# A change to a kernel

A Trainium2 kernel in raw Bass. Each change is traced through the code before it is run; then its result is given, and at the end why.

## The inputs

From the reference program:

~~~python
kernel_name = 'mk_conv_attn_hybrid_d2_conv_nchw128_r4_524494'
~~~

The reference program's inputs, by name, type and shape:

~~~text
x: float32 [8, 32, 16, 16]
L0_conv_w_off: float32 [18, 32, 3, 3]
L0_conv_b_off: float32 [18]
L0_conv_w_dcn: float32 [32, 32, 3, 3]
L1_attn_v_matrix: float32 [4, 8, 1, 32, 32]
L1_attn_q_matrix: float32 [4, 8, 1, 32, 32]
L1_ffn_gate_w: float32 [16, 32]
L1_ffn_gate_b: float32 [16]
L1_ffn_weight1: float32 [16, 33, 128]
L1_ffn_weight2: float32 [16, 129, 32]
~~~

## The kernel

This version passes the check below. Parts that the changes do not touch are left out, as marked.

~~~python
from contextlib import ExitStack
import numpy as np
import concourse.bass as bass
from concourse import mybir
F32 = mybir.dt.float32
ACT = mybir.ActivationFunctionType
ALU = mybir.AluOpType
AX = mybir.AxisListType
B, C, H, W = 8, 32, 16, 16
T = H * W
TAPS, KS = 9, 3
LAYERS, HEADS = 4, 8
E, HID, TOPK = 16, 128, 8
EPS = 1e-5
P = 128
GB = P // C
G = B // GB
HALVES = T // P
HR = H // HALVES
BR = 2
BP = BR * W
QB = HR // BR
WR = 4
WP = WR * W
OC = 2 * TAPS
PAIRS = GB
PN = G * PAIRS
CHUNKS = H - 2 * WR + 1
D = WR + W
HB = 4
RING = 3
def first_row(j, ky):
    return min(max(BR * j - 2 + ky, 0), H - WR)
def constants():
    p = np.arange(P)
    img, ch = p // C, p % C
    t = {}
    t["identity"] = np.eye(P)
    t["same_image"] = (img[:, None] == img[None, :])
    r, col = p // W, p % W
    k = np.arange(TAPS)
    x = col[:, None] + (k % KS - 1)[None]
    t["dx_base"] = x[:, :, None] - np.arange(W)
    y = r[:, None, None] + HR * np.arange(HALVES)[None, :, None] + (k // KS - 1)[None, None]
    low = np.array([[[first_row((HR * h + i) // BR, q // KS) for q in k] for h in range(HALVES)] for i in r])
    t["dy_base"] = (y - low)[..., None] - np.arange(WR)
    t["dy_all"] = y[:, 0, :, None] - np.arange(H)
    t["ones"] = np.ones((P, 1))
    t["first_identity"] = (p[:, None] == ch[None, :])
    t["center"] = (img[:, None] == img[None, :]) * ((ch[:, None] == ch[None, :]) - 1.0 / C)
    t["spread"] = (ch[:, None] == ch[None, :])
    t["image_expert"] = np.tile(img[:, None] == np.arange(GB), (1, E))
    t["quarter_expert"] = (img[:, None] == np.arange(E) % GB)
    t["own_image"] = (p % B)[:, None] == np.arange(B)
    t["expert_columns"] = np.zeros((P, P))
    t["expert_columns"][:E] = np.arange(E)[:, None] == (p // B)[None]
    return {n: np.ascontiguousarray(a.reshape(P, -1).astype(np.float32)) for n, a in t.items()}
FIRST = ("identity", "dx_base", "dy_base")
def build(nc, ap):
    consts = constants()
    first_w = sum(consts[n].shape[1] for n in FIRST)
    all_w = sum(a.shape[1] for a in consts.values())
    with ExitStack() as ctx:
        def sb(name, shape):
            return ctx.enter_context(nc.sbuf_tensor(name, shape, F32))
        def sem(name):
            return ctx.enter_context(nc.semaphore(name))
        table = sb("table", [P, all_w])
        at = {}
# ... lines 70 to 73 left out
        ident = at["identity"]
        same_image3 = at["same_image"].rearrange("p (b c) -> p b c", b=GB)
        x_in = [sb(f"x_in{g}", [P, T]) for g in range(G)]
        w_off = sb("w_off", [P, TAPS, GB * OC])
        b_off = sb("b_off", [GB * OC, 1])
        w_c = sb("w_c", [KS * C, KS, C])
        q_t = sb("q_t", [P, LAYERS, HEADS * C])
        v_d = sb("v_d", [P, LAYERS, HEADS, P])
# ... lines 82 to 90 left out
        gn_mv = sb("gn_mv", [P, G, 2])
        gn_r = sb("gn_r", [P, G, 6])
        gn_pad = [sb(f"gn_pad{g}", [P, H + 2, W + 2]) for g in range(G)]
        gn_x = [sb(f"gn_x{g}", [P, T]) for g in range(G)]
        off_s = sb("off_s", [GB * OC, G * HALVES, P])
        gn_t = [sb(f"gn_t{g}", [P, CHUNKS, P]) for g in range(G)]
        off_t = [sb(f"off_t{g}", [P, HALVES, GB * OC]) for g in range(G)]
        near_max = sb("near_max", [P, G])
        near_n = sb("near_n", [P, 1])
        is_far = ctx.enter_context(nc.sbuf_tensor("is_far", [1, 1], mybir.dt.int32))
# ... lines 101 to 103 left out
        samp = [sb(f"samp{g}", [KS * C, GB, KS, T]) for g in range(G)]
# ... lines 105 to 130 left out
        hid_d = sb("hid_d", [P, 4, 4 * 5 * B])
        ex_d = sb("ex_d", [P, B, C])
        y = [sb(f"y{g}", [P, T]) for g in range(G)]
        bank = [ctx.enter_context(nc.psum_tensor(f"bank{i}", [P, 512], F32)) for i in range(8)]
        ring = bank[:RING]
        smp_ps = bank[3:6]
        conv_ps = bank[6]
        off_cs = [bank[3], bank[4], bank[3], bank[4]]
        off_ps = [bank[5], bank[6], bank[7], bank[6]]
        tok_ps = [bank[7], bank[6]]
        chain_ps = [bank[1], bank[4]]
        ch_ps = [bank[2], bank[3]]
# ... lines 143 to 146 left out
        warm_ps = bank[7]
        s = {n: sem(n) for n in (
            "x0_in", "x1_in", "tab0_in", "tab1_in", "woff_in", "wk_in", "q_in", "vd_in", "ffn_in",
            "warm_set", "hid_set", "eps_set", "pad_set", "gn_var", "gn_std", "pad_done", "flat_done", "off_mm", "off_copy", "off_tr",
            "off_done", "dist", "abs", "hat", "near_max", "near_n", "near_mm", "near_done", "prod", "ring_mm", "evac",
            "smp_mm", "smp0_done", "smp1_done", "co_mm", "x1_done",
            "lg_mm", "top_done", "prob_done", "route_done", "rt_mm", "rt_done",
            "pl_mm", "pl_done", "sp_mm", "sp_done", "hid_mm", "hid_done", "ex_mm", "ex_done",
            "y_mm", "y0_done", "y1_done", "out_done", "vector_op", "act_table")}
# ... lines 156 to 158 left out
                  "move_mm", "move_done", "next_mm", "att_mm", "x2_done"):
            s[n] = [sem(f"{n}{g}") for g in range(G)]
        block = ctx.enter_context(nc.Block())
        BEFORE_WINDOWS = 2
        LEAD = 2
        def ring_use(n):
            return KS * (n + 1) + (KS if n >= BEFORE_WINDOWS else 0)
        WINDOW_USE = (0, KS * (BEFORE_WINDOWS + 1))
        @block.sync
        def _(sp):
            sp.dma_start(x_in[0][:], ap["x"][0]).then_inc(s["x0_in"], 16)
            sp.dma_start(table[:, :first_w], ap["table"][:, :first_w]).then_inc(s["tab0_in"], 16)
            sp.dma_start(b_off[:], ap["b_off"]).then_inc(s["woff_in"], 16)
            sp.dma_start(x_in[1][:], ap["x"][1]).then_inc(s["x1_in"], 16)
            sp.dma_start(table[:, first_w:], ap["table"][:, first_w:]).then_inc(s["tab1_in"], 16)
# ... lines 174 to 185 left out
        FFN_IN = 16 * 6
        @block.gpsimd
        def _(pool):
            pool.memset(warm[:], 0.0).then_inc(s["warm_set"], 1)
            pool.memset(eps[:], EPS).then_inc(s["eps_set"], 1)
            for g in range(G):
                pool.memset(gn_pad[g][:], 0.0).then_inc(s["pad_set"], 1)
            pool.memset(hid_d[:], 0.0).then_inc(s["hid_set"], 1)
        @block.vector
        def _(dve):
            own = {"sem": s["vector_op"], "n": 0}
            def link(ins):
                own["n"] += 1
                ins.then_inc(own["sem"], 1)
                dve.wait_ge(own["sem"], own["n"])
            def issue(ins):
                own["n"] += 1
                ins.then_inc(own["sem"], 1)
                return own["n"]
            def inverse_root(v, q, root_done, n, root, tmp, r, final):
                link(dve.reciprocal(q, v))
                dve.wait_ge(root_done, n)
                squared = issue(dve.scalar_tensor_tensor(out=tmp, in0=root, scalar=-0.5, in1=root, op0=ALU.mult,
                                                         op1=ALU.mult))
                issue(dve.tensor_tensor(r, root, q, ALU.mult))
                dve.wait_ge(own["sem"], squared)
                link(dve.tensor_tensor(tmp, tmp, q, ALU.mult))
                link(dve.scalar_tensor_tensor(out=final, in0=tmp, scalar=1.5, in1=r, op0=ALU.add, op1=ALU.mult))
            def group_norm(g):
                dve.wait_ge(s["x0_in"] if g == 0 else s["x1_in"], 16)
                link(dve.bn_stats(gn_stats[:, g, :], x_in[g][:]))
                r = gn_r
                dve.bn_aggr(gn_mv[:, g, :], gn_stats[:, g, :]).then_inc(s["gn_var"], 1)
                dve.wait_ge(s["gn_var"], g + 1)
                link(dve.tensor_scalar(r[:, g, 0:1], gn_mv[:, g, 1:2], EPS, None, ALU.add))
                inverse_root(r[:, g, 0:1], r[:, g, 2:3], s["gn_std"], g + 1, r[:, g, 1:2], r[:, g, 3:4], r[:, g, 5:6],
                             r[:, g, 4:5])
                dve.wait_ge(s["pad_set"], g + 1)
                dve.tensor_scalar(gn_pad[g][:, 1:H + 1, 1:W + 1], x_in[g][:].rearrange("p (h w) -> p h w", h=H),
                                  gn_mv[:, g, 0:1], r[:, g, 4:5], ALU.subtract, ALU.mult).then_inc(s["pad_done"], 1)
            def distance(g, h, off):
                o = off.rearrange("p (u a) -> p u a", a=2)
                d = hat[g][:, h].rearrange("p (b k) q -> p b k q", b=GB)
                for a, part, base in ((1, slice(WR, D), at["dx_base"]),
                                      (0, slice(0, WR), at["dy_base"][:, h * TAPS * WR:(h + 1) * TAPS * WR])):
                    n = part.stop - part.start
                    dve.tensor_tensor(
                        d[:, :, :, part],
                        base.rearrange("p (k q) -> p k q", k=TAPS).unsqueeze(1).broadcast_to([P, GB, TAPS, n]),
                        o[:, :, a].rearrange("p (b k) -> p b k", b=GB).unsqueeze(3).broadcast_to([P, GB, TAPS, n]),
                        ALU.add).then_inc(s["dist"], 1)
            def hat_values(g, h):
                if g == 0:
                    dve.wait_ge(s["abs"], h + 1)
                else:
                    dve.wait_ge(s["dist"], 2 * (HALVES + h + 1))
                    link(dve.scalar_tensor_tensor(out=hat[g][:, h], in0=hat[g][:, h], scalar=-1.0, in1=hat[g][:, h],
                                                  op0=ALU.mult, op1=ALU.max))
                dve.tensor_scalar(hat[g][:, h], hat[g][:, h], 1.0, 1.0, ALU.min, ALU.subtract).then_inc(s["hat"], 1)
            def largest(g):
                dve.wait_ge(s["off_done"], HALVES * (g + 1))
                dve.tensor_reduce(near_max[:, g:g + 1],
                                  off_t[g][:].rearrange("p h (u a) -> p (h u) a", a=2)[:, :, 0], AX.X, ALU.max,
                                  apply_absolute_value=True).then_inc(s["near_max"], 1)
            def count_near():
                dve.wait_ge(s["near_max"], G)
                dve.tensor_scalar(near_max[:], near_max[:], 1.0, 0.0, ALU.is_le, ALU.add,
                                  accum_out=near_n[:]).then_inc(s["near_n"], 1)
            def decide():
                dve.wait_ge(s["near_mm"], 1)
                dve.tensor_scalar(is_far[:], bank[7][0:1, 0:1], float(G * P), None,
                                  ALU.is_lt).then_inc(s["near_done"], 1)
            def product(n, h):
                g, b = divmod(n, PAIRS)
                if n >= HB:
                    dve.wait_ge(s["ring_mm"], ring_use(n - HB) + KS)
                dve.wait_ge(s["hat"], g * HALVES + h + 1)
                v = hat[g][:, h, b * TAPS:(b + 1) * TAPS, :]
                dve.tensor_tensor(hats[:, n % HB, :, h * WP:(h + 1) * WP].rearrange("p k (r q) -> p k r q", r=WR),
                                  v[:, :, 0:WR].unsqueeze(3).broadcast_to([P, TAPS, WR, W]),
                                  v[:, :, WR:D].unsqueeze(2).broadcast_to([P, TAPS, WR, W]),
                                  ALU.mult).then_inc(s["prod"], 1)
            def sampled(n):
                g, b = divmod(n, PAIRS)
                dve.wait_ge(s["smp_mm"], n + 1)
                dve.tensor_copy(samp[g][:, b, :, P:2 * P],
                                smp_ps[(2 * n + 1) % 3][0:KS * C, 0:KS * P].rearrange("p (k t) -> p k t", k=KS)
                                ).then_inc(s["smp1_done"], 1)
            def x1_sum(g, q):
                dve.wait_ge(q["co_mm"], g + 1)
                dve.tensor_tensor(x1[g][:], conv_ps[:, 0:T], x_in[g][:], ALU.add).then_inc(q["x1_done"], 1)
            def far_hats(g, h):
                o = off_t[g][:, h].rearrange("p (u a) -> p u a", a=2)[:, :, 0]
# ... lines 279 to 296 left out
            def far_convolve(g):
                for h in range(HALVES):
                    if g or h:
                        dve.wait_ge(far["prod"], (g * HALVES + h) * GB * KS)
                    far_hats(g, h)
                    for b in range(GB):
                        for ky in range(KS):
                            far_product(g, h, b, ky)
                x1_sum(g, far)
            seg = lambda a: a.rearrange("p (s c) -> p s c", c=C)
            def ln_variance(n, g):
                st = lambda k: ln_s[:, n, k, g, :]
                dve.wait_ge(s["ln_sq"][g], n + 1)
                dve.tensor_reduce(st(1), seg(ln_sq[g][:]), AX.X, ALU.add).then_inc(s["ln_var"][g], 1)
            def ln_scale(n, g):
                st = lambda k: ln_s[:, n, k, g, :]
                dve.wait_ge(s["ln_var"][g], n + 1)
                link(dve.tensor_scalar(st(2), st(1), 1.0 / C, EPS, ALU.mult, ALU.add))
                inverse_root(st(2), st(4), s["ln_std"][g], n + 1, st(3), st(5), st(0), st(6))
                dve.tensor_tensor(seg(z_t[n][g][:].rearrange("p h q -> p (h q)")), seg(tok_ps[g][:, 0:T]),
                                  st(6).unsqueeze(2).broadcast_to([P, 2 * GB, C]), ALU.mult).then_inc(s["zt_done"][g], 1)
            def gram_start(g):
                dve.wait_ge(s["gram_mm"][g], 1)
                dve.tensor_tensor(gram[g][:], tok_ps[g][:, 0:P], at["same_image"], ALU.mult).then_inc(s["gram_done"][g], 1)
            def chain_part(l, g):
                dve.wait_ge(s["part_mm"][g], l + 1)
                dve.scalar_tensor_tensor(out=part[g][:], in0=chain_ps[g][:, 0:P], scalar=1.0 / (T * HEADS),
                                         in1=at["first_identity"], op0=ALU.mult, op1=ALU.add).then_inc(s["part_done"][g], 1)
            def chain_step(l, g):
                dve.wait_ge(s["step_mm"][g], l + 1)
                dve.tensor_tensor(step[g][:], chain_ps[g][:, P:2 * P], at["same_image"],
                                  ALU.mult).then_inc(s["step_done"][g], 1)
            def chain_gram(l, g):
                dve.wait_ge(s["ga_mm"][g], l + 1)
                dve.tensor_tensor(ga[g][:], rep_ps[g][:, P:2 * P], at["same_image"],
                                  ALU.mult).then_inc(s["ga_done"][g], 1)
            def chain_next(l, g):
                dve.wait_ge(s["next_mm"][g], l + 1)
                dve.tensor_copy(gram[g][:], chain_ps[g][:, 2 * P:3 * P]).then_inc(s["gram_done"][g], 1)
            def x2_sum(g):
                dve.wait_ge(s["att_mm"][g], 1)
                dve.tensor_tensor(x2[g][:], ch_ps[g][:, 0:T], x1[g][:], ALU.add).then_inc(s["x2_done"][g], 1)
            def experts():
# ... lines 340 to 357 left out
                dve.tensor_tensor(pool_e[:].rearrange("p e (g b) -> p g e b", g=G),
                                  bank[5][:, 0:P].rearrange("p (g n) -> p g n", g=G)
                                  .rearrange("p g (e b) -> p g e b", e=E),
                                  at["quarter_expert"].unsqueeze(1).unsqueeze(3).broadcast_to([P, G, E, GB]),
                                  ALU.mult).then_inc(s["sp_done"], 1)
                dve.wait_ge(s["ex_mm"], 1)
                for g in range(G):
                    b = slice(g * GB, (g + 1) * GB)
                    dve.tensor_tensor(ex_d[:, b], bank[7][:, 0:C].unsqueeze(1).broadcast_to([P, GB, C]),
                                      at["own_image"][:, b].unsqueeze(2).broadcast_to([P, GB, C]),
                                      ALU.mult).then_inc(s["ex_done"], 1)
                dve.wait_ge(s["y_mm"], 1)
                dve.tensor_copy(y[0][:], ch_ps[0][:, 0:T]).then_inc(s["y0_done"], 1)
            for g in range(G):
                group_norm(g)
            dve.wait_ge(s["tab0_in"], 16)
            for h in range(HALVES):
                dve.wait_ge(s["off_tr"], h + 1)
                distance(0, h, off_ps[h][:, 0:GB * OC])
            for h in range(HALVES):
                hat_values(0, h)
                product(0, h)
            for n in range(1, PAIRS):
                for h in range(HALVES):
                    product(n, h)
            for h in range(HALVES):
                dve.wait_ge(s["off_tr"], HALVES + h + 1)
                distance(1, h, off_ps[HALVES + h][:, 0:GB * OC])
            for h in range(HALVES):
                hat_values(1, h)
            for g in range(G):
                largest(g)
            count_near()
            for n in range(HB, PN):
                sampled(n - HB)
                for h in range(HALVES):
                    product(n, h)
                if n == PN - 2:
                    decide()
            dve.wait_ge(s["near_done"], 1)
            far_flag = dve.value_load(is_far[0:1, 0:1], min_val=0, max_val=1)
            x1_sum(0, s)
# ... lines 400 to 454 left out
        def _(act):
            act.dma_start(w_off[:], ap["w_off"]).then_inc(s["woff_in"], 16)
            act.wait_ge(s["eps_set"], 1)
            act.activation(prob[:, 0:1], eps[:, 0:1], ACT.Sqrt).then_inc(s["act_table"], 1)
            def group_norm(g):
                act.wait_ge(s["gn_var"], g + 1)
                act.activation(gn_r[:, g, 1:2], gn_mv[:, g, 1:2], ACT.Sqrt, bias=eps[:, 0:1]).then_inc(s["gn_std"], 1)
            def flat(g):
                act.wait_ge(s["pad_done"], g + 1)
                act.copy(gn_x[g][:].rearrange("p (h w) -> p h w", h=H),
                         gn_pad[g][:, 1:H + 1, 1:W + 1]).then_inc(s["flat_done"], 1)
            def offsets(i):
                act.wait_ge(s["off_mm"], i + 1)
                if i == 0:
                    act.wait_ge(s["woff_in"], 32)
                act.activation(off_s[:, i, :], off_cs[i][0:GB * OC, 0:P], ACT.Identity,
                               bias=b_off[:, 0:1]).then_inc(s["off_copy"], 1)
            def magnitude(g, h):
                i = g * HALVES + h
                act.wait_ge(s["dist"], 2 * (i + 1))
                act.activation(hat[g][:, h], hat[g][:, h], ACT.Abs).then_inc(s["abs"], 1)
            def keep_offsets(g, h):
                i = g * HALVES + h
                act.wait_ge(s["dist"], 2 * (i + 1))
                act.copy(off_t[g][:, h], off_ps[i][:, 0:GB * OC]).then_inc(s["off_done"], 1)
            def windows(g):
                for i in range(KS):
                    act.wait_ge(s["ring_mm"], WINDOW_USE[g] + i + 1)
                    act.copy(gn_t[g][:, KS * i:KS * (i + 1)].rearrange("p w q -> p (w q)"),
                             ring[i][:, 0:KS * P]).then_inc(s["evac"], 1)
            def weights(n):
                if n >= 2:
                    act.wait_ge(s["smp_mm"], n - 1)
                for i in range(KS):
                    act.wait_ge(s["ring_mm"], ring_use(n) + i + 1)
                    act.copy(wts[:, n % 2, i * KS * P:(i + 1) * KS * P], ring[i][:, 0:KS * P]).then_inc(s["evac"], 1)
            def sampled(n):
                g, b = divmod(n, PAIRS)
                act.wait_ge(s["smp_mm"], n + 1)
                act.copy(samp[g][:, b, :, 0:P],
                         smp_ps[2 * n % 3][0:KS * C, 0:KS * P].rearrange("p (k t) -> p k t", k=KS)
                         ).then_inc(s["smp0_done"], 1)
            def far_convolve(g):
                act.wait_ge(s["x1_done"], g + 1)
                for h in range(HALVES):
                    for b in range(GB):
                        u = (g * HALVES + h) * GB + b
                        for ky in range(KS):
                            n = u * KS + ky
                            act.wait_ge(far["ring_mm"], n + 1)
                            for i in range(2):
                                act.copy(far_wts[:, i, :], ring[i][:, 0:KS * P]).then_inc(far["evac"], 1)
                        act.wait_ge(far["smp_mm"], u + 1)
                        act.copy(samp[g][:, b, :, h * P:(h + 1) * P],
                                 smp_ps[0][0:KS * C, 0:KS * P].rearrange("p (k t) -> p k t", k=KS)
                                 ).then_inc(far["smp_done"], 1)
            def ln_square(n, g):
                act.wait_ge(s["ln_mm"][g], n + 1)
                act.activation(ln_sq[g][:], tok_ps[g][:, 0:T], ACT.Square).then_inc(s["ln_sq"][g], 1)
            def ln_root(n, g):
                act.wait_ge(s["ln_var"][g], n + 1)
                act.activation(ln_s[:, n, 3, g, :], ln_s[:, n, 1, g, :], ACT.Sqrt, bias=eps[:, 0:1],
                               scale=1.0 / C).then_inc(s["ln_std"][g], 1)
            def z_copy(n, g):
                act.wait_ge(s["z_tr"][g], n + 1)
                act.copy(z[n][g][:], (ch_ps, tok_ps)[n][g][:, 0:T]).then_inc(s["z_done"][g], 1)
            def chain_heads(l, g):
                act.wait_ge(s["qg_mm"][g], l + 1)
                act.copy(qg[g][:], tok_ps[g][:, 0:HEADS * C]).then_inc(s["qg_done"][g], 1)
            def chain_repeat(l, g):
                act.wait_ge(s["rep_mm"][g], l + 1)
                act.copy(gram_r[g][:], rep_ps[g][:, 0:P]).then_inc(s["rep_done"][g], 1)
            def chain_next(l, g):
                act.wait_ge(s["next_mm"][g], l + 1)
                act.copy(gram[g][:], chain_ps[g][:, 2 * P:3 * P]).then_inc(s["gram_done"][g], 1)
            def chain_move(l, g):
                act.wait_ge(s["move_mm"][g], l + 1)
                act.copy(z[0][g][:], ch_ps[g][:, 0:T]).then_inc(s["move_done"][g], 1)
            for g in range(G):
                group_norm(g)
            flat(0)
            offsets(0)
            flat(1)
            offsets(1)
            magnitude(0, 0)
            magnitude(0, 1)
            windows(0)
            keep_offsets(0, 0)
            keep_offsets(0, 1)
            offsets(2)
            offsets(3)
            weights(0)
            weights(1)
            sampled(0)
            windows(1)
            keep_offsets(1, 0)
            weights(2)
            keep_offsets(1, 1)
            for n in range(1, PAIRS):
                sampled(n)
                weights(n + 2)
            act.wait_ge(s["near_done"], 1)
            far_flag = act.value_load(is_far[0:1, 0:1], min_val=0, max_val=1)
            act.br_ne(far_flag, 0, on_true="act_far0", on_false="act_near0")
# ... lines 559 to 629 left out
        def _(pe):
            def keep_busy(n):
                pe.wait_ge(s["warm_set"], 1)
                for _ in range(n):
                    pe.matmul(warm_ps[:, 0:T], warm[:, 0:P], warm[:], start=True, stop=True)
            def fill(n, out):
                for _ in range(n):
                    pe.matmul(out[:, 0:P], warm[:, 0:P], warm[:, 0:P], start=True, stop=True)
            def offsets(i, taps):
                g, h = divmod(i, HALVES)
                if taps.start == 0:
                    pe.wait_ge(s["pad_done"], g + 1)
                    if i == 0:
                        pe.wait_ge(s["woff_in"], 32)
                    if i >= 2:
                        pe.wait_ge(s["off_copy"], i - 1)
                for k in taps:
                    dy, dx = divmod(k, KS)
                    mm = pe.matmul(off_cs[i][0:GB * OC, 0:P].rearrange("p (r q) -> p r q", r=HR), w_off[:, k, :],
                                   gn_pad[g][:, h * HR + dy:h * HR + dy + HR, dx:dx + W],
                                   start=(k == 0), stop=(k == TAPS - 1))
                if taps.stop == TAPS:
                    mm.then_inc(s["off_mm"], 1)
            def offset_back(i):
                pe.wait_ge(s["off_copy"], i + 1)
                if i == G * HALVES - 1:
                    pe.wait_ge(s["off_done"], HALVES)
                pe.transpose(off_ps[i][:, 0:GB * OC], off_s[:, i, :],
                             ident[0:GB * OC, 0:GB * OC]).then_inc(s["off_tr"], 1)
            def ring_free(use):
                if use >= RING:
                    pe.wait_ge(s["evac"], use - RING + 1)
            def windows(g, parts):
                pe.wait_ge(s["flat_done"], g + 1)
                for i in parts:
                    ring_free(WINDOW_USE[g] + i)
                    for k in range(KS):
                        r = i * KS + k
                        mm = pe.transpose(ring[i][:, k * P:(k + 1) * P], gn_x[g][:, r * W:(r + 2 * WR) * W], ident)
                    mm.then_inc(s["ring_mm"], 1)
            def transposes(n):
                pe.wait_ge(s["prod"], HALVES * (n + 1))
                for ky in range(KS):
                    ring_free(ring_use(n) + ky)
                    for kx in range(KS):
                        mm = pe.transpose(ring[ky][:, kx * P:(kx + 1) * P], hats[:, n % HB, ky * KS + kx, :], ident)
                    mm.then_inc(s["ring_mm"], 1)
            def sample(n):
                g, b = divmod(n, PAIRS)
                if n == 1:
                    pe.wait_ge(s["off_done"], 1)
                if n:
                    pe.wait_ge(s["smp0_done"], n)
                    if n > 1:
                        pe.wait_ge(s["smp1_done"], n - 1)
                w = wts[:, n % 2, :].rearrange("q (y k m) -> q y k m", y=KS, k=KS)
                pe.wait_ge(s["evac"], ring_use(n) + KS)
                if n == PAIRS:
                    pe.wait_ge(s["evac"], WINDOW_USE[1] + KS)
                for j in range(QB):
                    cols = slice(j * BP, (j + 1) * BP)
                    for ky in range(KS):
                        for h in range(HALVES):
                            rows = slice(h * WP, (h + 1) * WP)
                            chunk = first_row(h * QB + j, ky) - h * WR
                            mm = pe.matmul(
                                smp_ps[(2 * n + h) % 3][ky * C:(ky + 1) * C, 0:KS * P]
                                .rearrange("p (k t) -> p k t", k=KS)[:, :, cols],
                                gn_t[g][rows, chunk, b * C:(b + 1) * C], w[rows, ky, :, cols], start=True, stop=True,
                                tile_position=(h * WP, ky * C))
                mm.then_inc(s["smp_mm"], 1)
            def contract(g, q):
                if q is far:
                    pe.wait_ge(far["smp_done"], GB * HALVES * (g + 1))
                else:
                    pe.wait_ge(s["smp0_done"], PAIRS * (g + 1))
                    pe.wait_ge(s["smp1_done"], PAIRS * (g + 1))
                    if g == 0:
                        pe.wait_ge(s["wk_in"], 16)
                if g:
                    pe.wait_ge(q["x1_done"], g)
                for k in range(KS):
                    for b in range(GB):
                        mm = pe.matmul(conv_ps[b * C:(b + 1) * C, 0:T], w_c[:, k, :], samp[g][:, b, k, :],
                                       start=(k == 0), stop=(k == KS - 1), tile_position=(0, b * C))
                mm.then_inc(q["co_mm"], 1)
            def count_near():
                pe.wait_ge(s["tab1_in"], 16)
                pe.wait_ge(s["near_n"], 1)
                pe.matmul(bank[7][0:1, 0:1], near_n[:], at["ones"], start=True, stop=True).then_inc(s["near_mm"], 1)
            def far_convolve(g):
                pe.wait_ge(s["x1_done"], g + 1)
                if g == 0:
                    pe.wait_ge(s["evac"], ring_use(PAIRS + 1) + KS)
                else:
                    pe.wait_ge(s["rep_done"][0], 1)
                    pe.wait_ge(s["part_done"][0], 1)
                    pe.wait_ge(s["z_done"][0], 1)
                flat = far_prod[:].rearrange("p k (i m) -> p k i m", i=2)
                for h in range(HALVES):
                    for b in range(GB):
                        u = (g * HALVES + h) * GB + b
                        for ky in range(KS):
                            n = u * KS + ky
                            pe.wait_ge(far["prod"], n + 1)
                            if n:
                                pe.wait_ge(far["evac"], 2 * n)
                            for i in range(2):
                                for kx in range(KS):
                                    mm = pe.transpose(ring[i][:, kx * P:(kx + 1) * P], flat[:, kx, i, :], ident)
                            mm.then_inc(far["ring_mm"], 1)
                            if ky == 0 and u:
                                pe.wait_ge(far["smp_done"], u)
                            pe.wait_ge(far["evac"], 2 * (n + 1))
                            for i in range(2):
                                mm = pe.matmul(smp_ps[0][ky * C:(ky + 1) * C, 0:KS * P],
                                               gn_t[g][:, i * (CHUNKS - 1), b * C:(b + 1) * C], far_wts[:, i, :],
                                               start=(i == 0), stop=(i == 1), tile_position=(0, ky * C))
                        mm.then_inc(far["smp_mm"], 1)
                contract(g, far)
                pe.wait_ge(far["x1_done"], g + 1)
# ... lines 751 to 760 left out
            def gram_start(g):
                pe.wait_ge(s["zt_done"][g], 1)
                for h in range(2):
                    mm = pe.matmul(tok_ps[g][:, 0:P], z_t[0][g][:, h, :], z_t[0][g][:, h, :], start=(h == 0), stop=(h == 1))
                mm.then_inc(s["gram_mm"][g], 1)
            def z_back(n, g):
                pe.wait_ge(s["zt_done"][g], n + 1)
                for h in range(2):
                    mm = pe.transpose((ch_ps, tok_ps)[n][g][:, h * P:(h + 1) * P], z_t[n][g][:, h, :], ident)
                mm.then_inc(s["z_tr"][g], 1)
            def chain_heads(l, g):
                pe.wait_ge(s["gram_done"][g], l + 1)
                pe.matmul(tok_ps[g][:, 0:HEADS * C], gram[g][:], q_t[:, l, :], start=True, stop=True).then_inc(s["qg_mm"][g], 1)
# ... lines 774 to 784 left out
            def chain_step(l, g):
                pe.wait_ge(s["part_done"][g], l + 1)
                pe.matmul(chain_ps[g][:, P:2 * P], at["spread"], part[g][:], start=True, stop=True).then_inc(s["step_mm"][g], 1)
            def chain_repeat(l, g):
                pe.matmul(rep_ps[g][:, 0:P], at["spread"], gram[g][:], start=True, stop=True).then_inc(s["rep_mm"][g], 1)
            def chain_gram(l, g):
                pe.wait_ge(s["rep_done"][g], l + 1)
                pe.matmul(rep_ps[g][:, P:2 * P], gram_r[g][:], part[g][:], start=True,
                          stop=True).then_inc(s["ga_mm"][g], 1)
# ... lines 794 to 803 left out
            def chain_next(l, g):
                pe.wait_ge(s["step_done"][g], l + 1)
                pe.wait_ge(s["ga_done"][g], l + 1)
                pe.matmul(chain_ps[g][:, 2 * P:3 * P], step[g][:], ga[g][:], start=True, stop=True).then_inc(s["next_mm"][g], 1)
            def attend(g):
                pe.wait_ge(s["step_done"][g], LAYERS)
                pe.wait_ge(s["move_done"][g], LAYERS - 1)
                pe.matmul(ch_ps[g][:, 0:T], step[g][:], z[0][g][:], start=True, stop=True).then_inc(s["att_mm"][g], 1)
            def gate_bias(m):
                if m == 0:
                    pe.wait_ge(s["ffn_in"], FFN_IN)
                pe.matmul(logit_ps[m][:, 0:T], at["expert_columns"][0:E, :], gate_b[:], start=True, stop=False)
            def gate_start(m):
                pe.wait_ge(s["z_done"][0], 2)
                pe.matmul(logit_ps[m][:, 0:T], gate_w[:, 0, :], z[1][0][:], start=False, stop=False)
            def keep_sum(g):
                pe.wait_ge(s["x2_done"][g], 1)
                pe.matmul(ch_ps[g][:, 0:T], ident, x2[g][:], start=True, stop=False)
            def experts():
# ... lines 823 to 854 left out
                for e in range(4):
                    for q in range(4):
                        mm = pe.matmul(bank[7][q * 4 * B:(q + 1) * 4 * B, 0:C], hid_d[:, q, e * 4 * B:(e + 1) * 4 * B],
                                       w2[:, 4 * q + e, :], start=False, stop=(e == 3),
                                       tile_position=(0, q * 4 * B), skip_group_check=True)
                mm.then_inc(s["ex_mm"], 1)
                fill(2, bank[0])
                for g in range(G):
                    pe.wait_ge(s["ex_done"], g + 1)
                    pe.matmul(ch_ps[g][:, 0:T], ex_d[:, g * GB:(g + 1) * GB, :].rearrange("p b o -> p (b o)"), route[:],
                              start=False, stop=True).then_inc(s["y_mm"], 1)
            keep_busy(7)
            offsets(0, range(0, TAPS))
            offsets(1, range(0, KS))
            pe.wait_ge(s["tab0_in"], 16)
            offset_back(0)
            offsets(1, range(KS, TAPS))
            windows(0, range(0, 1))
            offset_back(1)
            windows(0, range(1, KS))
            offsets(2, range(0, TAPS))
            offsets(3, range(0, KS))
            offset_back(2)
            offsets(3, range(KS, TAPS))
            def unit(n):
                transposes(n)
                if n == 0:
                    offset_back(3)
                if n == PAIRS:
                    count_near()
            unit(0)
            unit(1)
            sample(0)
            windows(1, range(KS))
            for n in range(BEFORE_WINDOWS, PAIRS + 1):
                unit(n)
                sample(n - 1)
            unit(PAIRS + 1)
            contract(0, s)
            pe.wait_ge(s["near_done"], 1)
            far_flag = pe.value_load(is_far[0:1, 0:1], min_val=0, max_val=1)
# ... lines 896 to 981 left out
def kernel(x, L0_conv_w_off, L0_conv_b_off, L0_conv_w_dcn, L1_attn_v_matrix, L1_attn_q_matrix,
# ... lines 983 to 988 left out
    a = {"table": np.concatenate([consts[n] for n in names], axis=1)}
    a["x"] = np.asarray(x).reshape(G, P, T)
    wo = np.asarray(L0_conv_w_off).reshape(OC, C, TAPS).transpose(1, 2, 0)
    w = np.zeros((GB, C, TAPS, GB, OC), f)
    for b in range(GB):
        w[b, :, :, b] = wo
    a["w_off"] = w.reshape(P, TAPS, GB * OC)
    a["b_off"] = np.tile(np.asarray(L0_conv_b_off), GB)[:, None]
    a["w_c"] = np.ascontiguousarray(np.asarray(L0_conv_w_dcn).transpose(2, 1, 3, 0)).reshape(KS * C, KS, C)
    q = np.asarray(L1_attn_q_matrix)[:, :, 0].transpose(3, 0, 1, 2).reshape(C, LAYERS, HEADS * C)
    a["q_t"] = np.tile(q, (GB, 1, 1))
# ... lines 1000 to 1016 left out
    ap = {n: nc.dram_tensor("in_" + n, v.shape, F32, kind="ExternalInput").ap() for n, v in a.items()}
    ap["out"] = nc.dram_tensor("out", (G, P, T), F32, kind="ExternalOutput").ap()
# ... lines 1019 to 1022 left out
~~~

## The check

Each version is built for the chip and then run in the instruction-level simulator with its race detector on. The run must end, and the outputs must be finite and agree with the reference within bounds. A version can fail by a data race, a semaphore race, a deadlock, NaN or inf, wrong values, a read of memory that it has not written, or a refusal by the build. The simulator fills memory that was never written with NaN and refuses most reads of bytes that still belong to an earlier tile.

## Change 1, to the kernel above

~~~diff
--- before.py
+++ after.py
@@ -46,6 +46,7 @@
     t["dy_base"] = (y - low)[..., None] - np.arange(WR)
     t["dy_all"] = y[:, 0, :, None] - np.arange(H)
     t["ones"] = np.ones((P, 1))
+    t["fold"] = (ch[:, None] == np.arange(OC)[None, :])
     t["first_identity"] = (p[:, None] == ch[None, :])
     t["center"] = (img[:, None] == img[None, :]) * ((ch[:, None] == ch[None, :]) - 1.0 / C)
     t["spread"] = (ch[:, None] == ch[None, :])
@@ -55,7 +56,7 @@
     t["expert_columns"] = np.zeros((P, P))
     t["expert_columns"][:E] = np.arange(E)[:, None] == (p // B)[None]
     return {n: np.ascontiguousarray(a.reshape(P, -1).astype(np.float32)) for n, a in t.items()}
-FIRST = ("identity", "dx_base", "dy_base")
+FIRST = ("identity", "fold", "dx_base", "dy_base")
 def build(nc, ap):
     consts = constants()
     first_w = sum(consts[n].shape[1] for n in FIRST)
@@ -74,8 +75,8 @@
         ident = at["identity"]
         same_image3 = at["same_image"].rearrange("p (b c) -> p b c", b=GB)
         x_in = [sb(f"x_in{g}", [P, T]) for g in range(G)]
-        w_off = sb("w_off", [P, TAPS, GB * OC])
-        b_off = sb("b_off", [GB * OC, 1])
+        w_off = sb("w_off", [P, TAPS, C])
+        b_off = sb("b_off", [P, 1])
         w_c = sb("w_c", [KS * C, KS, C])
         q_t = sb("q_t", [P, LAYERS, HEADS * C])
         v_d = sb("v_d", [P, LAYERS, HEADS, P])
@@ -92,7 +93,7 @@
         gn_r = sb("gn_r", [P, G, 6])
         gn_pad = [sb(f"gn_pad{g}", [P, H + 2, W + 2]) for g in range(G)]
         gn_x = [sb(f"gn_x{g}", [P, T]) for g in range(G)]
-        off_s = sb("off_s", [GB * OC, G * HALVES, P])
+        off_s = [sb(f"off_s{g}", [P, GB, T]) for g in range(G)]
         gn_t = [sb(f"gn_t{g}", [P, CHUNKS, P]) for g in range(G)]
         off_t = [sb(f"off_t{g}", [P, HALVES, GB * OC]) for g in range(G)]
         near_max = sb("near_max", [P, G])
@@ -131,12 +132,14 @@
         hid_d = sb("hid_d", [P, 4, 4 * 5 * B])
         ex_d = sb("ex_d", [P, B, C])
         y = [sb(f"y{g}", [P, T]) for g in range(G)]
-        bank = [ctx.enter_context(nc.psum_tensor(f"bank{i}", [P, 512], F32)) for i in range(8)]
+        low_banks = ctx.enter_context(nc.psum_tensor("low_banks", [P, 3, 512], F32))
+        mid_banks = ctx.enter_context(nc.psum_tensor("mid_banks", [P, 4, 512], F32))
+        top_bank = ctx.enter_context(nc.psum_tensor("top_bank", [P, 512], F32))
+        bank = [low_banks[:, i, :] for i in range(3)] + [mid_banks[:, i, :] for i in range(4)] + [top_bank[:]]
         ring = bank[:RING]
         smp_ps = bank[3:6]
         conv_ps = bank[6]
-        off_cs = [bank[3], bank[4], bank[3], bank[4]]
-        off_ps = [bank[5], bank[6], bank[7], bank[6]]
+        off_ps = [bank[7], bank[2], bank[6], bank[7]]
         tok_ps = [bank[7], bank[6]]
         chain_ps = [bank[1], bank[4]]
         ch_ps = [bank[2], bank[3]]
@@ -147,9 +150,9 @@
         warm_ps = bank[7]
         s = {n: sem(n) for n in (
             "x0_in", "x1_in", "tab0_in", "tab1_in", "woff_in", "wk_in", "q_in", "vd_in", "ffn_in",
-            "warm_set", "hid_set", "eps_set", "pad_set", "gn_var", "gn_std", "pad_done", "flat_done", "off_mm", "off_copy", "off_tr",
+            "warm_set", "hid_set", "eps_set", "pad_set", "gn_var", "gn_std", "pad_done", "flat_done", "flat1_done", "off_mm", "off_copy", "off_tr",
             "off_done", "dist", "abs", "hat", "near_max", "near_n", "near_mm", "near_done", "prod", "ring_mm", "evac",
-            "smp_mm", "smp0_done", "smp1_done", "co_mm", "x1_done",
+            "smp_mm", "smp0_done", "smp1_done", "smp1_second", "co_mm", "x1_done",
             "lg_mm", "top_done", "prob_done", "route_done", "rt_mm", "rt_done",
             "pl_mm", "pl_done", "sp_mm", "sp_done", "hid_mm", "hid_done", "ex_mm", "ex_done",
             "y_mm", "y0_done", "y1_done", "out_done", "vector_op", "act_table")}
@@ -159,7 +162,7 @@
                   "move_mm", "move_done", "next_mm", "att_mm", "x2_done"):
             s[n] = [sem(f"{n}{g}") for g in range(G)]
         block = ctx.enter_context(nc.Block())
-        BEFORE_WINDOWS = 2
+        BEFORE_WINDOWS = 0
         LEAD = 2
         def ring_use(n):
             return KS * (n + 1) + (KS if n >= BEFORE_WINDOWS else 0)
@@ -223,6 +226,9 @@
                 dve.wait_ge(s["pad_set"], g + 1)
                 dve.tensor_scalar(gn_pad[g][:, 1:H + 1, 1:W + 1], x_in[g][:].rearrange("p (h w) -> p h w", h=H),
                                   gn_mv[:, g, 0:1], r[:, g, 4:5], ALU.subtract, ALU.mult).then_inc(s["pad_done"], 1)
+            def flat():
+                dve.tensor_scalar(gn_x[1][:], x_in[1][:], gn_mv[:, 1, 0:1], gn_r[:, 1, 4:5], ALU.subtract,
+                                  ALU.mult).then_inc(s["flat1_done"], 1)
             def distance(g, h, off):
                 o = off.rearrange("p (u a) -> p u a", a=2)
                 d = hat[g][:, h].rearrange("p (b k) q -> p b k q", b=GB)
@@ -270,7 +276,7 @@
                 dve.wait_ge(s["smp_mm"], n + 1)
                 dve.tensor_copy(samp[g][:, b, :, P:2 * P],
                                 smp_ps[(2 * n + 1) % 3][0:KS * C, 0:KS * P].rearrange("p (k t) -> p k t", k=KS)
-                                ).then_inc(s["smp1_done"], 1)
+                                ).then_inc(s["smp1_second"], 1)
             def x1_sum(g, q):
                 dve.wait_ge(q["co_mm"], g + 1)
                 dve.tensor_tensor(x1[g][:], conv_ps[:, 0:T], x_in[g][:], ALU.add).then_inc(q["x1_done"], 1)
@@ -368,8 +374,12 @@
                                       ALU.mult).then_inc(s["ex_done"], 1)
                 dve.wait_ge(s["y_mm"], 1)
                 dve.tensor_copy(y[0][:], ch_ps[0][:, 0:T]).then_inc(s["y0_done"], 1)
+            def both_halves(n):
+                for h in range(HALVES):
+                    product(n, h)
             for g in range(G):
                 group_norm(g)
+            flat()
             dve.wait_ge(s["tab0_in"], 16)
             for h in range(HALVES):
                 dve.wait_ge(s["off_tr"], h + 1)
@@ -377,23 +387,22 @@
             for h in range(HALVES):
                 hat_values(0, h)
                 product(0, h)
-            for n in range(1, PAIRS):
-                for h in range(HALVES):
-                    product(n, h)
+            both_halves(1)
             for h in range(HALVES):
                 dve.wait_ge(s["off_tr"], HALVES + h + 1)
                 distance(1, h, off_ps[HALVES + h][:, 0:GB * OC])
-            for h in range(HALVES):
-                hat_values(1, h)
+            both_halves(2)
+            hat_values(1, 0)
+            both_halves(3)
+            hat_values(1, 1)
+            both_halves(4)
+            both_halves(5)
             for g in range(G):
                 largest(g)
             count_near()
-            for n in range(HB, PN):
-                sampled(n - HB)
-                for h in range(HALVES):
-                    product(n, h)
-                if n == PN - 2:
-                    decide()
+            both_halves(6)
+            decide()
+            both_halves(7)
             dve.wait_ge(s["near_done"], 1)
             far_flag = dve.value_load(is_far[0:1, 0:1], min_val=0, max_val=1)
             x1_sum(0, s)
@@ -459,16 +468,17 @@
             def group_norm(g):
                 act.wait_ge(s["gn_var"], g + 1)
                 act.activation(gn_r[:, g, 1:2], gn_mv[:, g, 1:2], ACT.Sqrt, bias=eps[:, 0:1]).then_inc(s["gn_std"], 1)
-            def flat(g):
-                act.wait_ge(s["pad_done"], g + 1)
-                act.copy(gn_x[g][:].rearrange("p (h w) -> p h w", h=H),
-                         gn_pad[g][:, 1:H + 1, 1:W + 1]).then_inc(s["flat_done"], 1)
-            def offsets(i):
-                act.wait_ge(s["off_mm"], i + 1)
-                if i == 0:
+            def flat():
+                act.wait_ge(s["pad_done"], 1)
+                act.copy(gn_x[0][:].rearrange("p (h w) -> p h w", h=H),
+                         gn_pad[0][:, 1:H + 1, 1:W + 1]).then_inc(s["flat_done"], 1)
+            def offsets(g):
+                act.wait_ge(s["off_mm"], g + 1)
+                if g == 0:
                     act.wait_ge(s["woff_in"], 32)
-                act.activation(off_s[:, i, :], off_cs[i][0:GB * OC, 0:P], ACT.Identity,
-                               bias=b_off[:, 0:1]).then_inc(s["off_copy"], 1)
+                for h in range(HALVES):
+                    act.activation(off_s[g][:, :, h * P:(h + 1) * P], mid_banks[:, :, h * P:(h + 1) * P],
+                                   ACT.Identity, bias=b_off[:, 0:1]).then_inc(s["off_copy"], 1)
             def magnitude(g, h):
                 i = g * HALVES + h
                 act.wait_ge(s["dist"], 2 * (i + 1))
@@ -477,8 +487,8 @@
                 i = g * HALVES + h
                 act.wait_ge(s["dist"], 2 * (i + 1))
                 act.copy(off_t[g][:, h], off_ps[i][:, 0:GB * OC]).then_inc(s["off_done"], 1)
-            def windows(g):
-                for i in range(KS):
+            def windows(g, parts):
+                for i in parts:
                     act.wait_ge(s["ring_mm"], WINDOW_USE[g] + i + 1)
                     act.copy(gn_t[g][:, KS * i:KS * (i + 1)].rearrange("p w q -> p (w q)"),
                              ring[i][:, 0:KS * P]).then_inc(s["evac"], 1)
@@ -494,6 +504,10 @@
                 act.copy(samp[g][:, b, :, 0:P],
                          smp_ps[2 * n % 3][0:KS * C, 0:KS * P].rearrange("p (k t) -> p k t", k=KS)
                          ).then_inc(s["smp0_done"], 1)
+            def sampled_second(n):
+                act.copy(samp[0][:, n, :, P:2 * P],
+                         smp_ps[(2 * n + 1) % 3][0:KS * C, 0:KS * P].rearrange("p (k t) -> p k t", k=KS)
+                         ).then_inc(s["smp1_done"], 1)
             def far_convolve(g):
                 act.wait_ge(s["x1_done"], g + 1)
                 for h in range(HALVES):
@@ -532,26 +546,26 @@
                 act.copy(z[0][g][:], ch_ps[g][:, 0:T]).then_inc(s["move_done"][g], 1)
             for g in range(G):
                 group_norm(g)
-            flat(0)
+            flat()
             offsets(0)
-            flat(1)
-            offsets(1)
+            windows(0, range(KS - 1))
             magnitude(0, 0)
             magnitude(0, 1)
-            windows(0)
             keep_offsets(0, 0)
             keep_offsets(0, 1)
-            offsets(2)
-            offsets(3)
+            offsets(1)
+            windows(0, range(KS - 1, KS))
+            windows(1, range(KS))
             weights(0)
             weights(1)
             sampled(0)
-            windows(1)
+            sampled_second(0)
+            weights(2)
             keep_offsets(1, 0)
-            weights(2)
             keep_offsets(1, 1)
             for n in range(1, PAIRS):
                 sampled(n)
+                sampled_second(n)
                 weights(n + 2)
             act.wait_ge(s["near_done"], 1)
             far_flag = act.value_load(is_far[0:1, 0:1], min_val=0, max_val=1)
@@ -635,32 +649,36 @@
             def fill(n, out):
                 for _ in range(n):
                     pe.matmul(out[:, 0:P], warm[:, 0:P], warm[:, 0:P], start=True, stop=True)
-            def offsets(i, taps):
+            def offsets(g):
+                pe.wait_ge(s["pad_done"], g + 1)
+                if g == 0:
+                    pe.wait_ge(s["woff_in"], 32)
+                else:
+                    pe.wait_ge(s["off_copy"], HALVES)
+                for k in range(TAPS):
+                    dy, dx = divmod(k, KS)
+                    j = k % 4
+                    for b in range(GB):
+                        rows = slice(b * C, (b + 1) * C)
+                        mm = pe.matmul(mid_banks[j * C:(j + 1) * C, b, 0:T]
+                                       .rearrange("p (r q) -> p r q", r=H), w_off[rows, k, :],
+                                       gn_pad[g][rows, dy:dy + H, dx:dx + W], start=(k < 4), stop=(k + 4 >= TAPS),
+                                       tile_position=(b * C, j * C), skip_group_check=True)
+                mm.then_inc(s["off_mm"], 1)
+            def offset_back(i):
                 g, h = divmod(i, HALVES)
-                if taps.start == 0:
-                    pe.wait_ge(s["pad_done"], g + 1)
-                    if i == 0:
-                        pe.wait_ge(s["woff_in"], 32)
-                    if i >= 2:
-                        pe.wait_ge(s["off_copy"], i - 1)
-                for k in taps:
-                    dy, dx = divmod(k, KS)
-                    mm = pe.matmul(off_cs[i][0:GB * OC, 0:P].rearrange("p (r q) -> p r q", r=HR), w_off[:, k, :],
-                                   gn_pad[g][:, h * HR + dy:h * HR + dy + HR, dx:dx + W],
-                                   start=(k == 0), stop=(k == TAPS - 1))
-                if taps.stop == TAPS:
-                    mm.then_inc(s["off_mm"], 1)
-            def offset_back(i):
                 pe.wait_ge(s["off_copy"], i + 1)
                 if i == G * HALVES - 1:
-                    pe.wait_ge(s["off_done"], HALVES)
-                pe.transpose(off_ps[i][:, 0:GB * OC], off_s[:, i, :],
-                             ident[0:GB * OC, 0:GB * OC]).then_inc(s["off_tr"], 1)
+                    pe.wait_ge(s["off_done"], 1)
+                for b in range(GB):
+                    mm = pe.matmul(off_ps[i][:, b * OC:(b + 1) * OC], off_s[g][:, b, h * P:(h + 1) * P], at["fold"],
+                                   start=True, stop=True)
+                mm.then_inc(s["off_tr"], 1)
             def ring_free(use):
                 if use >= RING:
                     pe.wait_ge(s["evac"], use - RING + 1)
             def windows(g, parts):
-                pe.wait_ge(s["flat_done"], g + 1)
+                pe.wait_ge(s["flat_done"] if g == 0 else s["flat1_done"], 1)
                 for i in parts:
                     ring_free(WINDOW_USE[g] + i)
                     for k in range(KS):
@@ -676,12 +694,12 @@
                     mm.then_inc(s["ring_mm"], 1)
             def sample(n):
                 g, b = divmod(n, PAIRS)
-                if n == 1:
-                    pe.wait_ge(s["off_done"], 1)
                 if n:
                     pe.wait_ge(s["smp0_done"], n)
-                    if n > 1:
+                    if 1 < n <= PAIRS + 1:
                         pe.wait_ge(s["smp1_done"], n - 1)
+                    elif n > PAIRS + 1:
+                        pe.wait_ge(s["smp1_second"], n - 1 - PAIRS)
                 w = wts[:, n % 2, :].rearrange("q (y k m) -> q y k m", y=KS, k=KS)
                 pe.wait_ge(s["evac"], ring_use(n) + KS)
                 if n == PAIRS:
@@ -703,7 +721,7 @@
                     pe.wait_ge(far["smp_done"], GB * HALVES * (g + 1))
                 else:
                     pe.wait_ge(s["smp0_done"], PAIRS * (g + 1))
-                    pe.wait_ge(s["smp1_done"], PAIRS * (g + 1))
+                    pe.wait_ge(s["smp1_done"] if g == 0 else s["smp1_second"], PAIRS)
                     if g == 0:
                         pe.wait_ge(s["wk_in"], 16)
                 if g:
@@ -864,32 +882,25 @@
                     pe.matmul(ch_ps[g][:, 0:T], ex_d[:, g * GB:(g + 1) * GB, :].rearrange("p b o -> p (b o)"), route[:],
                               start=False, stop=True).then_inc(s["y_mm"], 1)
             keep_busy(7)
-            offsets(0, range(0, TAPS))
-            offsets(1, range(0, KS))
+            offsets(0)
             pe.wait_ge(s["tab0_in"], 16)
+            windows(0, range(KS - 1))
             offset_back(0)
-            offsets(1, range(KS, TAPS))
-            windows(0, range(0, 1))
             offset_back(1)
-            windows(0, range(1, KS))
-            offsets(2, range(0, TAPS))
-            offsets(3, range(0, KS))
+            offsets(1)
+            pe.wait_ge(s["off_done"], HALVES)
+            windows(0, range(KS - 1, KS))
+            windows(1, range(KS))
             offset_back(2)
-            offsets(3, range(KS, TAPS))
-            def unit(n):
+            transposes(0)
+            offset_back(3)
+            transposes(1)
+            sample(0)
+            for n in range(2, PAIRS + 2):
                 transposes(n)
-                if n == 0:
-                    offset_back(3)
-                if n == PAIRS:
-                    count_near()
-            unit(0)
-            unit(1)
-            sample(0)
-            windows(1, range(KS))
-            for n in range(BEFORE_WINDOWS, PAIRS + 1):
-                unit(n)
-                sample(n - 1)
-            unit(PAIRS + 1)
+                if n <= PAIRS:
+                    sample(n - 1)
+            count_near()
             contract(0, s)
             pe.wait_ge(s["near_done"], 1)
             far_flag = pe.value_load(is_far[0:1, 0:1], min_val=0, max_val=1)
@@ -989,11 +1000,12 @@
     a = {"table": np.concatenate([consts[n] for n in names], axis=1)}
     a["x"] = np.asarray(x).reshape(G, P, T)
     wo = np.asarray(L0_conv_w_off).reshape(OC, C, TAPS).transpose(1, 2, 0)
-    w = np.zeros((GB, C, TAPS, GB, OC), f)
-    for b in range(GB):
-        w[b, :, :, b] = wo
-    a["w_off"] = w.reshape(P, TAPS, GB * OC)
-    a["b_off"] = np.tile(np.asarray(L0_conv_b_off), GB)[:, None]
+    w = np.zeros((GB, C, TAPS, C), f)
+    w[:, :, :, :OC] = wo
+    a["w_off"] = w.reshape(P, TAPS, C)
+    w = np.zeros((P, 1), f)
+    w[:OC, 0] = np.asarray(L0_conv_b_off)
+    a["b_off"] = w
     a["w_c"] = np.ascontiguousarray(np.asarray(L0_conv_w_dcn).transpose(2, 1, 3, 0)).reshape(KS * C, KS, C)
     q = np.asarray(L1_attn_q_matrix)[:, :, 0].transpose(3, 0, 1, 2).reshape(C, LAYERS, HEADS * C)
     a["q_t"] = np.tile(q, (GB, 1, 1))
~~~

### Trace

1. Hunks, in order.
- `fold`: new [128,18] table entry, moved into `FIRST`, so it arrives under `tab0_in`.
- `w_off` [128,9,32], `b_off` [128,1], `off_s[g]` [128,4,256].
- PSUM: `low_banks` = bank 0-2, `mid_banks` = bank 3-6, `top_bank` = bank 7. `off_cs` is removed. `off_ps` = banks 7, 2, 6, 7.
- New semaphores `flat1_done`, `smp1_second`.
- `BEFORE_WINDOWS = 0`: `ring_use(n)` = 3n+6, `WINDOW_USE` = (0,3).
- DVE: new `flat()` writes `gn_x[1]`; `sampled` increments `smp1_second`; the schedule is reordered.
- ACT: `flat` for g=0 only; `offsets(g)` reads all four mid banks; `windows` in parts; `sampled_second`; new order.
- PE: tiled `offsets`; `offset_back` by matmul with `fold`; new waits in `windows`, `sample`, `contract`; `off_done` wait dropped from `sample(1)`; new order.
- Host: zero-padded `w_off` and `b_off`.

2. Offset arithmetic. Tap k of image b uses rows 32b.. and writes bank 3+b, quadrant j = k%4. Each row tile has its own bank.
- Quadrant 0 takes k = 0, 4, 8; quadrants 1-3 take k and k+4. `start=(k < 4)` marks each first tap; `k + 4 >= TAPS` holds for k = 5..8, each last tap.
- The Trainium skill, PSUM page, states that a start clears bits only for the bank and the quadrants written, so the four groups stay independent.
- All 32 columns of `w_off` are used, so all 128 partitions by 256 columns are written before ACT reads them.
- `fold` sums the four quadrants for channels below 18. The bias is nonzero only on partitions 0-17, so it is added once.
- `offset_back` writes columns b*18 onward, the `(b, oc)` layout that `distance` expects. Four single matmuls in one bank accumulate nothing. The values are preserved.

3. First writes. `gn_x[1]` comes from DVE `flat()`; its scalars were finished behind `link` and the `gn_var` wait, and PE waits `flat1_done`. `off_s[g]` half h is `off_copy` number 2g+h+1 = i+1, matching `pe.wait_ge(s["off_copy"], i + 1)`. `fold` is covered by `tab0_in` before `offset_back(0)`.

4. Ring counts. PE order: uses 0,1, then 2, then 3,4,5, then transposes 0 at 6-8, 1 at 9-11. ACT evacuates in the same order. `product(4)` waits `ring_mm` ≥ 6+3 = 9, the end of `transposes(0)`, which frees `hats` slot 0. The count agrees.

5. Bank 2 is both `off_ps[1]` and `ring[2]`. Does `windows(0, range(2,3))` overwrite live offsets? It follows `pe.wait_ge(s["off_done"], HALVES)`, which is `keep_offsets(0,1)`, itself behind `dist` ≥ 4. Both readers are finished.

6. Mid banks. PE `offsets(1)` waits `off_copy` ≥ 2, so the g=0 reads are complete. `offset_back(2)` writes bank 6 columns 0:72 after `off_copy` ≥ 3 only, while the fourth copy reads bank 6 columns 128:256. Is this a bank collision?
- PE has just passed `ring_free(5)`, `evac` ≥ 3, which is ACT's `windows(0,[2])` copy, issued after both copies of `offsets(1)`. The Trainium skill, PSUM page, gives ScalarE's queue as strict FIFO, so the increment comes from a later instruction of the same queue. No wait names `off_copy` 4; the order is indirect.
- `offset_back(0)` on bank 7 follows only PE's own warm-up matmuls. `offset_back(3)` on bank 7 waits `off_done` ≥ 1 and `off_copy` ≥ 4.
- `sample(0)` writes banks 3, 4 after PE has seen `off_copy` ≥ 4. The dropped `off_done` wait guarded bank 5, which is no longer one of the `off_ps` banks.

7. Two readers of one bank? `keep_offsets(g,h)` waits `dist` ≥ 2(i+1), the end of DVE's reads of `off_ps[i]`; DVE's next `distance` is on another bank (7 then 2; 6 then 7). `sampled` and `sampled_second` for n<4 are both on ACT.

8. Sample banks. `sample(n)` writes slots 2n%3 and (2n+1)%3: (0,1), (2,0), (1,2), (0,1), (2,0).
- n=1: slot 0 was read by `sampled(0)`, `smp0_done` ≥ 1.
- n=2: slot 1 was read by `sampled_second(0)`, `smp1_done` ≥ 1; slot 2 by `sampled(1)`, `smp0_done` ≥ 2.
- n=4: slot 2 needs `smp1_done` ≥ 3, slot 0 `smp0_done` ≥ 4; n=5 needs `smp1_done` ≥ 4; n=6 needs `smp1_second` ≥ 1, DVE `sampled(4)`.
- `sampled_second(n)` has no wait of its own but follows `act.wait_ge(s["smp_mm"], n + 1)` in `sampled(n)`.

9. Can the waits all be met? 
- PE `offsets(1)` needs `pad_done` 2, early on DVE. ACT `offsets(1)` follows the keeps, which need only `dist` 4.
- PE `offset_back(2)`, `transposes(0)` (`prod` 2, `evac` 4-6), `offset_back(3)`, `transposes(1)` (`prod` 4, `evac` 7-9 from `weights(0)`). DVE gives `prod` 4 before waiting `off_tr` 3 and 4.
- `sample(0)` needs `evac` 9. `transposes(2)` needs `prod` 6 and `evac` 10-12 from `weights(1)`, both available.
- ACT `weights(2)` needs `smp_mm` 1 and `ring_mm` 13-15, then the keeps, `off_done` 3, 4.
- `sample(1)` needs `evac` 12. `transposes(3)` needs `evac` 13-15; `sample(2)` needs `smp0_done` 2. ACT `weights(3)` then gets `ring_mm` 16-18.
- `both_halves(4)` needs `ring_mm` 9 and `hat` 3, 4; `both_halves(5)` needs 12. `transposes(5)` needs `prod` 12 and `evac` 19-21 from `weights(4)`, which needs `smp_mm` 3.
- DVE `largest`, `count_near`, then `both_halves(6)` at `ring_mm` 15. PE `count_near` supplies `near_mm`; `both_halves(7)` needs 18. `contract(0)` needs `smp0_done` 4 and `smp1_done` 4, given after `sample(3)`. No cycle appears.

10. Later writes to banks 7 and 6. `count_near` on PE waits `near_n`, behind `largest(1)` and `off_done` ≥ 4, so the readers of `off_ps[3]` are done. `contract(0)` overwrites bank 6 (`off_ps[2]`) after that same wait, which covers `keep_offsets(1,0)`.

11. DVE neighbours. `hat_values(1,h)` waits `dist` 6 and 8 and links its first op; `product` waits `hat`. The removed loop took only `sampled(0..3)` with it, now on ACT. `hats` slots 2 and 3 are first written without a wait, as n<4. Rewriting slot 2 at n=6 follows `transposes(2)`.

12. Legality. ACT reads four banks in one activation, 4×128 elements with a step along the partition's own row; GpSimd touches no PSUM. Tile positions match the start partitions, 32b for operands and 32j for the output. `off_s` grows by 6 KiB per partition while `w_off` shrinks; the total cannot be formed. The near and far branches after `near_done` are left out; the shown `smp1_second` count of 4 fits four DVE `sampled` calls there.

13. Weighing. No certain fault was found. The riskiest new access is `offset_back(2)` writing bank 6 with only `off_copy` ≥ 3; it is closed by `ring_free(5)`, `pe.wait_ge(s["evac"], use - RING + 1)`, met by an ACT copy queued after the last read of the mid banks. A race report there is the main possibility, a build refusal of the tiled or multi-bank operands the second. The forecast is a pass.

Verdict before the run: it passes the check (chance of passing: 66 in 100).

### Result

The version passed the check. It also gave the right result on a Trainium2 chip.

## Why change 1 passed

A near version failed with a data race:

~~~text
PsumBankConflict: PSUM bank conflict (core 0): PE WRITE(bank3) and the earlier PE WRITE(bank3) both use PSUM bank 3, partitions 0-31, and nothing orders them: the earlier instruction is PE instruction #8 and engine PE is only synchronized with PE instructions through #0. PSUM collision: two Tensor Engine matmuls from different row tiles (stationary operands at SBUF partitions 0 and 32, tiling mode 32x32) write the same PSUM bank quadrant (partitions 0-31 and 0-31) without ordering. The PE array runs different row tiles of one tiling mode concurrently; on trn2 this is NRT error 1004 (PSUM_COLLISION) at 4 or more fp32 columns per matmul and silently wrong sums at 1-2 columns.
[cut]
~~~

From that version to this one (the hunks that bear on the fault; 7 others are left out):

~~~diff
--- before.py
+++ after.py
@@ -133,10 +133,12 @@
         ex_d = sb("ex_d", [P, B, C])
         y = [sb(f"y{g}", [P, T]) for g in range(G)]
-        bank = [ctx.enter_context(nc.psum_tensor(f"bank{i}", [P, 512], F32)) for i in range(8)]
+        low_banks = ctx.enter_context(nc.psum_tensor("low_banks", [P, 3, 512], F32))
+        mid_banks = ctx.enter_context(nc.psum_tensor("mid_banks", [P, 4, 512], F32))
+        top_bank = ctx.enter_context(nc.psum_tensor("top_bank", [P, 512], F32))
+        bank = [low_banks[:, i, :] for i in range(3)] + [mid_banks[:, i, :] for i in range(4)] + [top_bank[:]]
         ring = bank[:RING]
         smp_ps = bank[3:6]
         conv_ps = bank[6]
-        off_cs = bank[3:5]
-        off_ps = [bank[5], bank[6], bank[7], bank[6]]
+        off_ps = [bank[7], bank[2], bank[6], bank[7]]
         tok_ps = [bank[7], bank[6]]
         chain_ps = [bank[1], bank[4]]
@@ -476,8 +478,6 @@
                     act.wait_ge(s["woff_in"], 32)
                 for h in range(HALVES):
-                    for i in range(2):
-                        act.activation(off_s[g][:, 2 * i:2 * i + 2, h * P:(h + 1) * P],
-                                       off_cs[i][:].rearrange("p (b t) -> p b t", b=2)[:, :, h * P:(h + 1) * P],
-                                       ACT.Identity, bias=b_off[:, 0:1]).then_inc(s["off_copy"], 1)
+                    act.activation(off_s[g][:, :, h * P:(h + 1) * P], mid_banks[:, :, h * P:(h + 1) * P],
+                                   ACT.Identity, bias=b_off[:, 0:1]).then_inc(s["off_copy"], 1)
             def magnitude(g, h):
                 i = g * HALVES + h
@@ -660,5 +661,5 @@
                     for b in range(GB):
                         rows = slice(b * C, (b + 1) * C)
-                        mm = pe.matmul(off_cs[b // 2][j * C:(j + 1) * C, b % 2 * T:(b % 2 + 1) * T]
+                        mm = pe.matmul(mid_banks[j * C:(j + 1) * C, b, 0:T]
                                        .rearrange("p (r q) -> p r q", r=H), w_off[rows, k, :],
                                        gn_pad[g][rows, dy:dy + H, dx:dx + W], start=(k < 4), stop=(k + 4 >= TAPS),
~~~

The tightest place is the tiled offset convolution in PE's `offsets(g)`. Image b takes its operands from partitions 32b onward with `tile_position=(b * C, j * C)`, so the four images are four row tiles.

The deciding rule comes from the message and agrees with the Trainium skill, page "PSUM — Partial Sum Buffer": different row tiles of one tiling mode must not write the same bank and quadrant unordered, even at disjoint columns.

The near version wrote `off_cs[b // 2][j * C:(j + 1) * C, b % 2 * T:(b % 2 + 1) * T]`. At k = 0, b = 0 and b = 1 both land in bank 3, partitions 0-31, from stationary partitions 0 and 32, as the message reports. Seven warm-up matmuls come first, so "PE instruction #8" is likely the b = 0 matmul. At 256 columns the message gives error 1004 on the chip (not run).

The passing line is `mid_banks[j * C:(j + 1) * C, b, 0:T]`: image b owns bank 3 + b for all nine taps, so each bank is written by one row tile only. Making banks 3-6 one tensor lets ACT read all four in one activation per half, and `off_ps` moves to banks 7, 2, 6, 7.

The trace in hindsight. Step 2 decided it with "Each row tile has its own bank", though it gave no rule, and step 13 ranked `offset_back(2)` on bank 6 as the riskiest access.



The pass settles both doubts of step 13: the build accepted the tiled and four-bank operands, and no race was reported on bank 6. There the indirect order of step 6 is enough: PE waits `evac` ≥ 3, raised by an ACT copy queued after both `offsets(1)` activations. Step 12 rested on left-out lines for the four DVE `sampled` calls behind `smp1_second` and for the space total.

To carry over. When a change splits a matmul into row tiles through `tile_position`, list the bank and quadrant that each row tile writes; two row tiles of one tiling mode in one bank and quadrant collide even at disjoint columns, unless a wait or an explicit drain orders them.
